# A change to a kernel

A Trainium2 kernel in Tile for eight cores. Each change is traced through the code before it is run; then its result is given, and at the end why.

## The inputs

From the reference program:

~~~python
kernel_name = 'mk_xattn_ffn_d1_seqx_r4_b8bc81'
~~~

The reference program's inputs, by name, type and shape, before any split over the cores:

~~~text
x: bfloat16 [8, 112, 1024]
ctx_4096: bfloat16 [8, 375, 1024]
L0_xattn_Wq: bfloat16 [1024, 4096]
L0_xattn_Wk: bfloat16 [1024, 512]
L0_xattn_Wv: bfloat16 [1024, 512]
L0_xattn_Wo: bfloat16 [4096, 1024]
L0_ffn_gate_w: bfloat16 [1024, 8]
L0_ffn_up_w: bfloat16 [1024, 2048]
L0_ffn_down_w: bfloat16 [2048, 1024]
L0_ffn_fc1_w: bfloat16 [1024, 512]
L0_ffn_fc2_w: bfloat16 [512, 1024]
L0_ffn_expert_w: bfloat16 [512, 512]
L0_ffn_ln_gamma: bfloat16 [1024]
L0_ffn_ln_beta: bfloat16 [1024]
~~~

## The kernel

This version passes the check below.

~~~python
import contextlib
import ml_dtypes
import numpy as np
import concourse.bass as bass
import concourse.tile as tile
from concourse import mybir
from concourse.libnrt import (
    PhysicalAddress,
    TRN2_NUM_CORES_PER_NODE,
    get_dma_mask_from_physical,
    logical_to_physical_core_id,
)
from concourse.kernels.custom_comms.operand import DstId, remote_transfer
BF = mybir.dt.bfloat16
F32 = mybir.dt.float32
ACTF = mybir.ActivationFunctionType
ALU = mybir.AluOpType
AX = mybir.AxisListType
D = 1024
NT = 112
NC_ = 375
KV = NT + NC_
KVP = 512
H2 = NT // 2
EPS = 1e-5
XPAD = 384
LAP = XPAD - NC_
CN = (128, 128, 128, KV - XPAD)
NDT = 20
def input_shard_spec():
    pair = ("core_a", "core_b")
    return {
        "x": (pair, None, None),
        "ctx_4096": (pair, None, None),
        "L0_xattn_Wq": (None, "hbm"),
        "L0_xattn_Wk": (None, "hbm"),
        "L0_xattn_Wv": (None, "hbm"),
        "L0_xattn_Wo": ("hbm", None),
    }
def _arm_info(arm):
    rank = arm.logical % 8
    first = arm.logical - rank
    phys = [
        logical_to_physical_core_id(
            (first + r) % TRN2_NUM_CORES_PER_NODE, arm.node_id_4, trn_type="TRN2"
        )
        for r in range(8)
    ]
    return rank, phys
def _engines(ps, pd, n=16):
    mask = get_dma_mask_from_physical(ps, pd)
    mine = [e for e in range(16) if mask >> e & 1][:n]
    return sum(1 << e for e in mine), len(mine)
def kernel(tc, ins, outs):
    nc = tc.nc
    x_in, ctx_in = ins["x"], ins["ctx_4096"]
    wq_in, wk_in, wv_in, wo_in = (ins["L0_xattn_" + n] for n in ("Wq", "Wk", "Wv", "Wo"))
    f = {n: ins["L0_ffn_" + n] for n in ("gate_w", "up_w", "down_w", "fc1_w", "fc2_w", "expert_w", "ln_gamma", "ln_beta")}
    out = outs[0]
    ET = mybir.EngineType
    ident_d = nc.inline_tensor(np.eye(128).astype(ml_dtypes.bfloat16), name="ident_table")
    nc.scalar.preload_act_table_set("natural_log_exp_and_others")
    with (
        tc.sbuf_pool(name="w", bufs=1) as wp,
        tc.sbuf_pool(name="work", bufs=2) as sp,
        tc.psum_pool(name="psc", bufs=2) as p_sc,
        tc.psum_pool(name="ppt", bufs=2) as p_pt,
        tc.psum_pool(name="pav", bufs=1) as p_av,
        tc.psum_pool(name="pmm", bufs=3) as p_mm,
        tc.tile_pool(name="dram", bufs=1, space=bass.MemoryType.DRAM) as dp,
    ):
        def pers(name, shape, dt=BF, tag=None):
            return wp.tile(shape, dt, name=name, tag=tag or name)
        ident = pers("ident", [128, 128])
        ones = pers("ones", [128, 128])
        onesm = pers("onesm", [128, 128])
        xin = pers("xin", [NT, 2, D])
        wkv = pers("wkv", [128, 2, 8, 256], tag="WKV")
        wk, wv = wkv[:, 0], wkv[:, 1]
        wq = [pers("wq0", [128, 8, 1024], tag="W1"), pers("wq1", [128, 8, 1024], tag="W2")]
        wo = [pers("wo0", [128, 16, 512]), pers("wo1", [128, 16, 512])]
        up = [pers("up0", [128, 8, 1024]), pers("up1", [128, 8, 1024])]
        hTb = [pers("hT0", [128, 8, XPAD], tag="HT0"), pers("hT1", [128, 8, XPAD + 16])]
        ctxs = [[(0, 128), (128, 128), (256, NC_ - 256)],
                [(0, 128 - LAP), (128 - LAP, 128), (256 - LAP, 128)]]
        hT = [[h[:, :, o + a:o + a + n] for a, n in cx] for h, o, cx in zip(hTb, (0, LAP), ctxs)]
        xT = pers("xT", [128, 8, 2, NT])
        q0 = pers("q0", [128, 2, 8, NT])
        q1 = pers("q1", [128, 2, 2, 8, H2])
        kT = [pers("kT_0", [128, 2, KV]), pers("kT_1", [128, 2, KV])]
        v = [pers("v_0", [128, 4, 256]), pers("v_1", [128, 4, 256])]
        a0 = pers("a0", [128, 16, NT])
        a1 = pers("a1", [128, 2, 2, 8, H2])
        part = [pers(f"part{t}", [128, 8, H2]) for t in range(2)]
        recv = [pers(f"recv{t}", [128, 8, H2]) for t in range(2)]
        own0 = pers("own0", [128, 8, H2], F32)
        probs = [pers(f"probs{i}", [128, KVP]) for i in range(6)]
        gamma = pers("gamma", [H2, D])
        beta = pers("beta", [H2, D])
        epst = pers("epst", [128, 1], F32)
        gate = pers("gate", [128, 8, 8])
        exw = pers("exw", [128, 4, 512])
        HALVES, WHOLE = [slice(0, 512), slice(512, D)], [slice(0, D)]
        groups = [(0, 0, H2, WHOLE), (1, 0, H2, HALVES)]
        gath = [[dp.tile([8, g[2], p.stop - p.start], BF, name=f"gath{i}{j}") for j, p in enumerate(g[3])]
                for i, g in enumerate(groups)]
        dma = nc.sync.dma_start
        wkr = wk_in.rearrange("(k p) n -> p k n", p=128)
        adma = nc.scalar.dma_start
        rows = ctx_in.rearrange("b s d -> (b s) d")
        def ctx_load(b, c):
            r0 = c * 128 + b * (2 * NC_ - XPAD)
            nc.sync.dma_start_transpose(out=hTb[b][:, :, c * 128:(c + 1) * 128], in_=rows[r0:r0 + 128, :])
        ctx_load(0, 0)
        adma(out=wk, in_=wkr)
        pid = nc.sync.partition_id()
        own = (pid & 1) * H2
        oth = H2 - own
        dma(out=xin[0:H2], in_=x_in[:, bass.ds(oth, H2), :].rearrange("b s d -> s b d"))
        dma(out=xin[H2:NT], in_=x_in[:, bass.ds(own, H2), :].rearrange("b s d -> s b d"))
        ctx_load(0, 1)
        ctx_load(0, 2)
        ctx_load(1, 0)
        dma(out=ident[:], in_=ident_d[:])
        dma(out=wv, in_=wv_in.rearrange("(k p) n -> p k n", p=128))
        ctx_load(1, 1)
        ctx_load(1, 2)
        pid_a = nc.scalar.partition_id()
        wqv = wq_in.rearrange("(k p) n -> p k n", p=128)
        for i in range(4):
            dma(out=wq[0][:, :, i * 256:(i + 1) * 256], in_=wqv[:, :, i * 256:(i + 1) * 256])
        nc.vector.memset(probs[0][:], 0.0)
        nc.gpsimd.memset(epst[:], EPS)
        nc.gpsimd.memset(ones[:], 1.0)
        nc.gpsimd.memset(onesm[:], 1.0 / D)
        for t in probs[1:]:
            nc.gpsimd.memset(t[:, KV:KVP], 0.0)
        mm = nc.tensor.matmul
        def rstd_of(mv, n):
            rstd = sp.tile([n, 1], F32, name="rstd", tag="rstd")
            nc.scalar.activation(rstd[:], mv[:, 1:2], ACTF.Ln, bias=epst[0:n], scale=1.0)
            nc.scalar.activation(rstd[:], rstd[:], ACTF.Exp, scale=-0.5)
            return rstd
        def aggr(st, n):
            mv = sp.tile([n, 2], F32, name="mv", tag="mv")
            nc.vector.bn_aggr(mv[:], st[:].rearrange("p a b -> p (a b)"))
            return mv
        xn, ln1 = [], {}
        def ln1_stats(b):
            st = sp.tile([NT, 2, 6], F32, name="st", tag="bnst")
            for i in range(2):
                nc.vector.bn_stats(st[:, i, :], xin[:, b, i * 512:(i + 1) * 512])
            ln1[b] = aggr(st, NT)
        def ln1_stats_act(b):
            junk = sp.tile([NT, D], BF, name="junk", tag="xn", bufs=3)
            sums = sp.tile([NT, 2], F32, name="sums", tag="sums")
            nc.scalar.activation(junk[:], xin[:, b, :], ACTF.Copy, accum_out=sums[:, 0:1])
            nc.scalar.activation(junk[:], xin[:, b, :], ACTF.Square, accum_out=sums[:, 1:2])
            mv = sp.tile([NT, 2], F32, name="mv", tag="mv")
            sq = sp.tile([NT, 1], F32, name="msq", tag="msq")
            nc.vector.tensor_scalar(mv[:], sums[:], 1.0 / D, None, op0=ALU.mult)
            nc.vector.tensor_tensor(sq[:], mv[:, 0:1], mv[:, 0:1], op=ALU.mult)
            nc.vector.tensor_tensor(mv[:, 1:2], mv[:, 1:2], sq[:], op=ALU.subtract)
            nc.vector.tensor_scalar(mv[:, 1:2], mv[:, 1:2], 0.0, None, op0=ALU.max)
            ln1[b] = mv
        def ln1_norm(b):
            mv = ln1[b]
            rstd = rstd_of(mv, NT)
            t = sp.tile([NT, D], BF, name=f"xn{b}", tag="xn", bufs=3)
            nc.vector.tensor_scalar(t[:], xin[:, b, :], mv[:, 0:1], rstd[:], op0=ALU.subtract, op1=ALU.mult)
            xn.append(t)
        evac_turn = [0]
        early = [True]
        def evac(dst, src):
            evac_turn[0] ^= 1
            if evac_turn[0] or early[0]:
                nc.scalar.copy(dst, src)
            else:
                nc.vector.tensor_copy(dst, src)
        def x_transpose(b):
            def go():
                ps = p_mm.tile([128, 8, 128], BF, name="tps", tag="mm")
                for k in range(8):
                    nc.tensor.transpose(ps[:, k, 0:NT], xn[b][:, k * 128:(k + 1) * 128], ident[0:NT, 0:NT])
                if b == 0:
                    nc.vector.tensor_copy(xT[:, :, b, :], ps[:, :, 0:NT])
                    nc.vector.tensor_copy(hTb[0][:, :, NC_:XPAD], ps[:, :, 0:LAP])
                else:
                    nc.scalar.copy(xT[:, :, b, :], ps[:, :, 0:NT])
                    nc.scalar.copy(hTb[1][:, :, XPAD:XPAD + LAP], ps[:, :, 0:LAP])
            return go
        def k_ctx(b, c):
            def go():
                ps = p_mm.tile([128, 2, 128], F32, name="kps", tag="mm")
                a, n = ctxs[b][c]
                for h in range(2):
                    for k in range(8):
                        mm(ps[:, h, 0:n], wk[:, k, h * 128:(h + 1) * 128], hT[b][c][:, k, :], start=(k == 0), stop=(k == 7))
                evac(kT[b][:, :, a:a + n], ps[:, :, 0:n])
            return go
        def k_x(h):
            def go():
                ps = p_mm.tile([128, 2, NT], F32, name="kxps", tag="mm")
                for k in range(8):
                    mm(ps[:].rearrange("p b n -> p (b n)"), wk[:, k, h * 128:(h + 1) * 128],
                       xT[:, k].rearrange("p b n -> p (b n)"), start=(k == 0), stop=(k == 7))
                nc.vector.tensor_copy(kT[0][:, h, NC_:KV], ps[:, 0, :])
                nc.scalar.copy(kT[1][:, h, NC_:KV], ps[:, 1, :])
            return go
        def v_proj(b, c):
            def go():
                ps = p_mm.tile([128, 512], F32, name="vps", tag="mm")
                n = CN[c]
                for k in range(8):
                    if c == 3:
                        lhs = xT[:, k, b, NT - n:NT]
                    else:
                        lhs = hTb[b][:, k, b * LAP + c * 128:b * LAP + (c + 1) * 128]
                    mm(ps[0:n, 0:256], lhs, wv[:, k, :], start=(k == 0), stop=(k == 7))
                evac(v[b][0:n, c, :], ps[0:n, 0:256])
            return go
        SC = float(1.0 / np.sqrt(128.0))
        def q_proj(kv, g):
            def go():
                ps = p_mm.tile([128, 2, 2, NT], F32, name="qps", tag="mm")
                for i in range(2):
                    for k in range(8):
                        mm(ps[:, i].rearrange("p b n -> p (b n)"), wq[kv][:, k, (g + i) * 128:(g + i + 1) * 128],
                           xT[:, k].rearrange("p b n -> p (b n)"), start=(k == 0), stop=(k == 7))
                nc.vector.tensor_scalar(q0[:, kv, g:g + 2, :], ps[:, :, 0, :], SC, None, op0=ALU.mult)
                nc.scalar.mul(
                    q1[:, kv, :, g:g + 2, :].rearrange("p t g n -> p g t n"),
                    ps[:, :, 1, :].rearrange("p g (t n) -> p g t n", t=2), SC)
            return go
        def q_early(g):
            def go():
                ps = p_mm.tile([128, 2, 168], F32, name="qps", tag="mm")
                for i in range(2):
                    for k in range(8):
                        mm(ps[:, i], wq[1][:, k, (g + i) * 128:(g + i + 1) * 128],
                           xT[:, k].rearrange("p b n -> p (b n)")[:, 0:168], start=(k == 0), stop=(k == 7))
                nc.vector.tensor_scalar(q0[:, 1, g:g + 2, :], ps[:, :, 0:NT], SC, None, op0=ALU.mult)
                nc.scalar.mul(q1[:, 1, 0, g:g + 2, :], ps[:, :, NT:168], SC)
            return go
        def q_late(g):
            def go():
                ps = p_mm.tile([128, 4, H2], F32, name="qps", tag="mm")
                for i in range(4):
                    for k in range(8):
                        mm(ps[:, i], wq[1][:, k, (g + i) * 128:(g + i + 1) * 128], xT[:, k, 1, H2:NT],
                           start=(k == 0), stop=(k == 7))
                nc.scalar.mul(q1[:, 1, 1, g:g + 4, :], ps[:], SC)
            return go
        chunks = []
        for kv in range(2):
            qf = q0[:, kv].rearrange("p g n -> p (g n)")
            af = a0[:, kv * 8:(kv + 1) * 8, :].rearrange("p g n -> p (g n)")
            for j in range(7):
                chunks.append((0, kv, 128, qf[:, j * 128:(j + 1) * 128], af[:, j * 128:(j + 1) * 128]))
        for js in (range(4), range(4, 7)):
            for kv in range(2):
                qf = q1[:, kv].rearrange("p t g n -> p (t g n)")
                af = a1[:, kv].rearrange("p t g n -> p (t g n)")
                for j in js:
                    chunks.append((1, kv, 128, qf[:, j * 128:(j + 1) * 128], af[:, j * 128:(j + 1) * 128]))
        NCH = len(chunks)
        state, sums_of = {}, {}
        ris = pers("ris", [128, NCH], F32)
        def stage_s(i):
            b, kv, m, q, _ = chunks[i]
            ps = p_sc.tile([128, 512], F32, name="sps", tag="sc")
            mm(ps[0:m, 0:KV], q, kT[b][:, kv, :], start=True, stop=True)
            nm = sp.tile([128, 1], F32, name="nm", tag="nm", bufs=4)
            nc.vector.tensor_reduce(nm[0:m], ps[0:m, 0:KV], axis=AX.X, op=ALU.max, negate=True)
            pr = probs[i % 6]
            rs = sp.tile([128, 1], F32, name="rs", tag="rs", bufs=4)
            nc.scalar.activation(pr[0:m, 0:KV], ps[0:m, 0:KV], ACTF.Exp, bias=nm[0:m], scale=1.0, accum_out=rs[0:m])
            ri = ris[:, i:i + 1]
            nc.vector.reciprocal(ri[0:m], rs[0:m])
            sums_of[i] = ri
            if i < NDT:
                nc.vector.tensor_scalar(pr[:, 0:KV], pr[:, 0:KV], ri, None, op0=ALU.mult)
                pt = sp.tile([128, 4, 128], BF, name="ptd", tag="ptd", bufs=5)
                nc.sync.dma_start_transpose(out=pt[:], in_=pr[:])
                state[i] = pt
                return
            dg = sp.tile([128, 128], BF, name="dg", tag="dg", bufs=4)
            nc.vector.tensor_scalar(dg[0:m, 0:m], ident[0:m, 0:m], ri[0:m], None, op0=ALU.mult)
            state[i] = (pr, dg)
        def stage_t(i):
            b, kv, m, _, _ = chunks[i]
            pr, dg = state.pop(i)
            ps = p_pt.tile([128, 4, 128], F32, name="ptps", tag="pt")
            for c in range(4):
                mm(ps[:, c, 0:m], pr[0:m, c * 128:(c + 1) * 128], dg[0:m, 0:m], start=True, stop=True)
            pt = sp.tile([128, 4, 128], BF, name="pt", tag="pt", bufs=3)
            nc.scalar.copy(pt[:, :, 0:m], ps[:, :, 0:m])
            state[i] = pt
        def stage_v(i):
            b, kv, m, _, dst = chunks[i]
            pt = state.pop(i)
            pl, tg = (p_pt, "pt") if i < NDT - 2 and i % 3 else (p_av, "av")
            ps = pl.tile([128, 128], F32, name="avps", tag=tg)
            for c in range(4):
                n = CN[c]
                mm(ps[:, 0:m], v[b][0:n, c, kv * 128:(kv + 1) * 128], pt[0:n, c, 0:m], start=(c == 0), stop=(c == 3))
            if i < NDT:
                nc.scalar.copy(dst, ps[:, 0:m])
            else:
                nc.vector.tensor_copy(dst, ps[:, 0:m])
        wo_t = {}
        def wo_both(c):
            def go():
                if c % 4 == 0:
                    wo_t[0] = p_mm.tile([128, 4, NT], F32, name="wops", tag="mm")
                ps = wo_t[0]
                for h in range(16):
                    mm(ps[:, c % 4, :], wo[c // 4][:, h, (c % 4) * 128:(c % 4 + 1) * 128], a0[:, h, :],
                       start=(h == 0), stop=False, skip_group_check=True)
                mm(ps[:, c % 4, H2:NT], xin[:, 0, c * 128:(c + 1) * 128], ident[0:NT, H2:NT],
                   start=False, stop=True, skip_group_check=True)
                if c % 4 == 3:
                    nc.vector.tensor_copy(part[0][:, c - 3:c + 1, :], ps[:, :, 0:H2])
                    nc.scalar.copy(own0[:, c - 3:c + 1, :], ps[:, :, H2:NT])
            return go
        def wo_peer(c):
            def go():
                if c == 0:
                    wo_t[1] = p_mm.tile([128, 8, H2], F32, name="wop", tag="mm")
                ps = wo_t[1]
                for h in range(16):
                    mm(ps[:, c, :], wo[c // 4][:, h, (c % 4) * 128:(c % 4 + 1) * 128], a1[:, h // 8, 0, h % 8, :],
                       start=(h == 0), stop=(h == 15))
                if c == 7:
                    evac(part[1][:], ps[:])
            return go
        ffn = {0: {}, 1: {}}
        ffw = {}
        def wo_own(cs, hs):
            def go():
                if 2 not in wo_t:
                    wo_t[2] = p_mm.tile([128, 8, H2], F32, name="woo", tag="mm")
                ps = wo_t[2]
                for c in cs:
                    for h in hs:
                        mm(ps[:, c, :], wo[c // 4][:, h, (c % 4) * 128:(c % 4 + 1) * 128], a1[:, h // 8, 1, h % 8, :],
                           start=(h == 0 and c == 0), stop=False, skip_group_check=True)
                    if 15 in hs:
                        mm(ps[:, c, :], xin[:, 1, c * 128:(c + 1) * 128], ident[0:NT, H2:NT],
                           start=False, stop=True, skip_group_check=True)
                if 15 in hs and 7 in cs:
                    S = ffn[1]
                    S["x2"] = sp.tile([128, 8, H2], BF, name="x2", tag="x2")
                    S["sq"] = sp.tile([128, 8, H2], BF, name="sq", tag="sq")
                    nc.vector.tensor_tensor(S["x2"][:], ps[:], recv[1][:], op=ALU.add)
                    nc.vector.tensor_tensor(S["sq"][:], S["x2"][:], S["x2"][:], op=ALU.mult)
            return go
        def x2_first():
            S = ffn[0]
            S["x2"] = sp.tile([128, 8, H2], BF, name="x2", tag="x2")
            S["sq"] = sp.tile([128, 8, H2], BF, name="sq", tag="sq")
            nc.gpsimd.tensor_tensor(S["x2"][:], own0[:], recv[0][:], op=ALU.add)
            nc.vector.tensor_tensor(S["sq"][:], S["x2"][:], S["x2"][:], op=ALU.mult)
        def ln2(t):
            S = ffn[t]
            def go():
                ps = p_mm.tile([128, 2, H2], F32, name="lnps", tag="mm")
                for i, s in enumerate((S["x2"], S["sq"])):
                    for k in range(8):
                        mm(ps[:, i, :], onesm[:], s[:, k, :], start=(k == 0), stop=(k == 7))
                mean = sp.tile([128, H2], F32, name="mean", tag="mean")
                var = sp.tile([128, H2], F32, name="var", tag="var")
                yc = sp.tile([128, 8, H2], F32, name="yc", tag="yc", bufs=1)
                nc.vector.tensor_copy(mean[:], ps[:, 0, :])
                nc.vector.tensor_tensor(var[:], mean[:], mean[:], op=ALU.mult)
                nc.vector.tensor_tensor(var[:], ps[:, 1, :], var[:], op=ALU.subtract)
                nc.vector.tensor_scalar(var[:], var[:], 0.0, None, op0=ALU.max)
                nc.scalar.activation(var[:], var[:], ACTF.Ln, bias=epst[:], scale=1.0)
                nc.scalar.activation(var[:], var[:], ACTF.Exp, scale=-0.5)
                nc.vector.tensor_tensor(yc[:], S["x2"][:], mean[:].unsqueeze(1).to_broadcast([128, 8, H2]), op=ALU.subtract)
                S["yT"] = sp.tile([128, 8, H2], BF, name="yT", tag="yT")
                nc.vector.tensor_tensor(S["yT"][:], yc[:], var[:].unsqueeze(1).to_broadcast([128, 8, H2]), op=ALU.mult)
            return go
        tail = [{} for _ in groups]
        def x2_rows(gi):
            t, lo, n, _ = groups[gi]
            G = tail[gi]
            def unit(i):
                def go():
                    if "xb" not in G:
                        G["xb"] = sp.tile([n, D], BF, name="xb", tag="xn", bufs=3)
                    ps = p_sc.tile([n, 512], F32, name="x2ps", tag="sc")
                    for c in range(4):
                        mm(ps[:, c * 128:(c + 1) * 128], ffn[t]["x2"][:, i * 4 + c, lo:lo + n], ident[:], start=True, stop=True)
                    nc.vector.tensor_tensor(G["xb"][:, HALVES[i]], ps[:], beta[0:n, HALVES[i]], op=ALU.add)
                return go
            return [unit(i) for i in range(2)]
        def ffn_units(t):
            S = ffn[t]
            def gate_u():
                ps = p_mm.tile([H2, 8], F32, name="gps", tag="mm")
                for k in range(8):
                    mm(ps[:], S["yT"][:, k, :], gate[:, k, :], start=(k == 0), stop=(k == 7))
                top = sp.tile([H2, 8], F32, name="top", tag="top")
                nc.vector.max(top[:], ps[:])
                rw = sp.tile([H2, 1], F32, name="rw", tag="rw")
                nc.vector.tensor_tensor(rw[:], top[:, 0:1], top[:, 1:2], op=ALU.add)
                dg = sp.tile([H2, H2], BF, name="rwd", tag="rwd")
                nc.vector.tensor_scalar(dg[:], ident[0:H2, 0:H2], rw[:], None, op0=ALU.mult)
                S["dg"] = dg
            def fc1_u():
                ps = p_mm.tile([128, 4, H2], F32, name="f1ps", tag="mm")
                for m in range(4):
                    for k in range(8):
                        mm(ps[:, m, :], ffw["fc1"][:, k, m * 128:(m + 1) * 128], S["yT"][:, k, :], start=(k == 0), stop=(k == 7))
                z = sp.tile([128, 4, H2], BF, name="z", tag="z")
                nc.scalar.copy(z[:], ps[:])
                S["z"] = z
            hid = S["hid"] = sp.tile([128, 16, H2], BF, name="hid", tag="hid")
            def up_u(j):
                def go():
                    ps = p_mm.tile([128, 4, H2], F32, name="ups", tag="mm")
                    for m in range(4):
                        for k in range(8):
                            lo = (j % 2) * 512 + m * 128
                            mm(ps[:, m, :], up[j // 2][:, k, lo:lo + 128], S["yT"][:, k, :],
                               start=(k == 0), stop=(k == 7))
                    r = sp.tile([128, 4, H2], BF, name="relu", tag="relu")
                    nc.scalar.activation(r[:], ps[:], ACTF.Relu)
                    nc.vector.tensor_tensor(hid[:, j * 4:(j + 1) * 4, :], r[:], r[:], op=ALU.mult)
                return go
            def bc_u():
                ps = p_mm.tile([128, H2], F32, name="bcps", tag="mm")
                mm(ps[:], ones[0:H2, :], S["dg"][:], start=True, stop=True)
                bc = sp.tile([128, H2], F32, name="bc", tag="bc")
                nc.vector.tensor_copy(bc[:], ps[:])
                S["bc"] = bc
            def ex_u():
                ps = p_mm.tile([128, 4, H2], F32, name="exps", tag="mm")
                for m in range(4):
                    for k in range(4):
                        mm(ps[:, m, :], exw[:, k, m * 128:(m + 1) * 128], S["z"][:, k, :], start=(k == 0), stop=(k == 3))
                e = sp.tile([128, 4, H2], BF, name="ex", tag="ex")
                nc.vector.tensor_tensor(e[:], ps[:], S["bc"][:].unsqueeze(1).to_broadcast([128, 4, H2]), op=ALU.mult)
                S["ex"] = e
            return dict(gate=gate_u, fc1=fc1_u, up=[up_u(j) for j in range(4)], bc=bc_u, ex=ex_u)
        def tail_units(gi):
            t, lo, n, _ = groups[gi]
            S, G = ffn[t], tail[gi]
            last = gi == len(groups) - 1
            pool, tag = (p_sc, "sc") if gi == 1 else (p_pt, "pt")
            def down_u(c):
                def go(middle=None):
                    q = c // 2
                    if c % 2 == 0 or last and c == 7:
                        G["dps"] = p_mm.tile([128, 2, n], F32, name="dps", tag="mm")
                    ps = G["dps"]
                    for i in range(16):
                        if i == 8 and middle:
                            middle()
                        mm(ps[:, c % 2, :], ffw[f"down{c // 4}"][:, i, (c % 4) * 128:(c % 4 + 1) * 128], S["hid"][:, i, lo:lo + n],
                           start=(i == 0), stop=False)
                    for i in range(4):
                        mm(ps[:, c % 2, :], ffw["fc2"][:, i, c * 128:(c + 1) * 128], S["ex"][:, i, lo:lo + n], start=False, stop=(i == 3))
                    if last and c >= 6:
                        if c == 6:
                            G["sT", q] = sp.tile([128, 2, n], BF, name="sT", tag="sT", bufs=4)
                            nc.scalar.copy(G["sT", q][:, 0, :], ps[:, 0, :])
                        else:
                            nc.vector.tensor_copy(G["sT", q][:, 1, :], ps[:, 1, :])
                    elif c % 2:
                        sT = sp.tile([128, 2, n], BF, name="sT", tag="sT", bufs=4)
                        nc.scalar.copy(sT[:], ps[:])
                        G["sT", q] = sT
                return go
            if last:
                where = [(0, 512), (512, 384), (896, 128)]
            else:
                where = [(0, 512), (512, 512)]
            def back_u(j):
                c0, w = where[j]
                def go():
                    if j == 0:
                        G["st"] = sp.tile([n, len(where), 6], F32, name="fst", tag=f"fst{gi}")
                    pl, tg = (p_av, "av") if last and j == 2 else (pool, tag)
                    ps = G["fin", j] = pl.tile([n, 512], F32, name="finps", tag=tg)
                    for c in range(c0 // 128, (c0 + w) // 128):
                        mm(ps[:, c * 128 - c0:(c + 1) * 128 - c0], G["sT", c // 2][:, c % 2, :], ident[:], start=True, stop=True)
                    nc.vector.bn_stats(G["st"][:, j, :], ps[:, 0:w])
                return go
            def fin_u():
                mv = aggr(G["st"], n)
                rstd = rstd_of(mv, n)
                nmr = sp.tile([n, 1], F32, name="nmr", tag="nmr")
                u = sp.tile([n, D], BF, name="u", tag="nrm")
                r = G["res"] = sp.tile([n, D], BF, name="res", tag="res")
                if last:
                    lo, hi = HALVES
                    ngm = sp.tile([n, 1], F32, name="ngm", tag="ngm")
                    nc.vector.tensor_scalar(ngm[:], mv[:, 0:1], -1.0, None, op0=ALU.mult)
                    nc.vector.scalar_tensor_tensor(u[:, lo], G["fin", 0][:], mv[:, 0:1], gamma[0:n, lo], op0=ALU.subtract, op1=ALU.mult)
                    nc.scalar.activation(nmr[:], ngm[:], ACTF.Identity, scale=rstd[:])
                    (c1, w1), (c2, w2) = where[1:]
                    nc.scalar.activation(u[:, c1:c1 + w1], G["fin", 1][:, 0:w1], ACTF.Identity, bias=nmr[:], scale=rstd[:])
                    nc.vector.tensor_scalar(u[:, lo], u[:, lo], rstd[:], None, op0=ALU.mult)
                    nc.vector.tensor_tensor(r[:, lo], u[:, lo], G["xb"][:, lo], op=ALU.add)
                    nc.vector.tensor_scalar(u[:, c2:c2 + w2], G["fin", 2][:, 0:w2], mv[:, 0:1], rstd[:], op0=ALU.subtract, op1=ALU.mult)
                    nc.vector.tensor_tensor(u[:, hi], u[:, hi], gamma[0:n, hi], op=ALU.mult)
                    nc.vector.tensor_tensor(r[:, hi], u[:, hi], G["xb"][:, hi], op=ALU.add)
                else:
                    nc.vector.scalar_tensor_tensor(nmr[:], mv[:, 0:1], -1.0, rstd[:], op0=ALU.mult, op1=ALU.mult)
                    for i, h in enumerate(HALVES):
                        nc.scalar.activation(u[:, h], G["fin", i][:], ACTF.Identity, bias=nmr[:], scale=rstd[:])
                    for i, h in enumerate(HALVES):
                        e = nc.vector if i else nc.gpsimd
                        e.tensor_tensor(u[:, h], u[:, h], gamma[0:n, h], op=ALU.mult)
                        e.tensor_tensor(r[:, h], u[:, h], G["xb"][:, h], op=ALU.add)
            return [down_u(c) for c in range(8)], [back_u(j) for j in range(len(where))], fin_u
        GROUPS = [list(range(8))]
        POOL = [mybir.EngineType.Pool]
        NARMS = 4 * TRN2_NUM_CORES_PER_NODE
        coll = contextlib.ExitStack()
        cc = []
        def open_collective():
            cc.append(coll.enter_context(tc.collective(
                replica_groups=GROUPS, shared_outs=[r[:] for r in recv] + [g[:] for gt in gath for g in gt], sems=6)))
        def send_peer(t):
            tcc = cc[0]
            for arm in tc.SwitchCoreId(POOL, n=NARMS):
                rank, phys = _arm_info(arm)
                pd = phys[rank ^ 1]
                mask, n = _engines(phys[rank], pd)
                pa = PhysicalAddress.from_phys(pd)
                tcc.remote_dma_fused([remote_transfer(
                    dst_ids=[DstId(rid=arm.pa.rid, pnc=pa.pnc)], dma_engine_mask=mask,
                    remote_sem=tcc.sems[t].sem, src=part[t][:].rearrange("p a b -> p (a b)"),
                    dst=recv[t][:].rearrange("p a b -> p (a b)"))])
                tcc.wait_inc(tcc.sems[t], n, acquire=[recv[t][:]])
        def send_out(gi):
            tcc = cc[0]
            t, lo, n, pieces = groups[gi]
            res = tail[gi]["res"]
            for arm in tc.SwitchCoreId(POOL, n=NARMS):
                rank, phys = _arm_info(arm)
                for i, p in enumerate(pieces):
                    sem = tcc.sems[2 + gi + i]
                    if rank == 0:
                        total = sum(_engines(phys[r], phys[0])[1] for r in range(1, 8))
                        tcc.wait_inc(sem, total, acquire=[gath[gi][i][:]])
                    else:
                        mask, ne = _engines(phys[rank], phys[0])
                        pa = PhysicalAddress.from_phys(phys[0])
                        tcc.remote_dma_fused([remote_transfer(
                            dst_ids=[DstId(rid=arm.pa.rid, pnc=pa.pnc)], dma_engine_mask=mask,
                            remote_sem=sem.sem, src=res[:, p], dst=gath[gi][i][rank, :, :])])
            nc.sync.dma_start(out=out[t, lo:lo + n, :], in_=res[:])
            ov = out[:].rearrange("(k b) s d -> b k s d", b=2)
            for i, p in enumerate(pieces):
                gv = gath[gi][i][:].rearrange("(k h) s d -> h k s d", h=2)
                nc.sync.dma_start(out=ov[t, :, H2 + lo:H2 + lo + n, p], in_=gv[1], cond=(pid == 0))
                if gi == 0:
                    nc.sync.dma_start(out=ov[t, 1:4, lo:lo + n, p], in_=gv[0, 1:4], cond=(pid == 0))
                else:
                    nc.scalar.dma_start(out=ov[t, 1:4, lo:lo + n, p], in_=gv[0, 1:4], cond=(pid_a == 0))
        with tc.manual_schedule(engines={ET.PE, ET.Activation, ET.DVE, ET.SP}):
            wps = p_mm.tile([128, 512], F32, name="wps", tag="mm")
            def warm(n):
                for _ in range(n):
                    mm(wps[:], probs[0][:, 0:128], probs[0][:], start=True, stop=True)
            warm(10)
            ln1_stats(0)
            k_ctx(0, 0)()
            ln1_stats_act(1)
            ln1_norm(0)
            ln1_norm(1)
            warm(3)
            k_ctx(0, 1)()
            k_ctx(0, 2)()
            k_ctx(1, 0)()
            x_transpose(0)()
            x_transpose(1)()
            v_proj(0, 0)()
            v_proj(0, 1)()
            pieces = []
            def later(tile_, rows_, cols, src):
                def go(after=None, pool=False):
                    t, view = tile_(), src()
                    dst = t[:, rows_, cols]
                    if after is not None:
                        (nc.gpsimd if pool else nc.vector).tensor_copy(dst[0:1, 0, 0:1], after)
                    (nc.gpsimd.dma_start if pool else dma)(out=dst, in_=view)
                pieces.append(go)
            def made(name, shape, tag):
                if name not in ffw:
                    ffw[name] = pers(name, shape, tag=tag)
                return ffw[name]
            def weight(tile_, src, nk, step, col0, ncol):
                for k in range(0, nk, step):
                    later(tile_, slice(k, k + step), slice(0, ncol),
                          lambda k=k: src.rearrange("(k p) n -> p k n", p=128)[:, k:k + step, col0:col0 + ncol])
            for i in range(4):
                later(lambda: wq[1], slice(0, 8), slice(i * 256, (i + 1) * 256),
                      lambda i=i: wqv[:, :, 1024 + i * 256:1024 + (i + 1) * 256])
            for i in range(2):
                weight(lambda i=i: wo[i], wo_in, 16, 2, i * 512, 512)
            weight(lambda: made("fc1", [128, 8, 512], "HT0"), f["fc1_w"], 8, 2, 0, 512)
            weight(lambda: gate, f["gate_w"], 8, 8, 0, 8)
            for i in range(2):
                weight(lambda i=i: up[i], f["up_w"], 8, 1, i * 1024, 1024)
            weight(lambda: exw, f["expert_w"], 4, 2, 0, 512)
            weight(lambda: made("down0", [128, 16, 512], "W1"), f["down_w"], 16, 2, 0, 512)
            weight(lambda: made("fc2", [128, 4, 1024], "WKV"), f["fc2_w"], 4, 1, 0, 1024)
            for i in range(2):
                for k in (0, 8):
                    later(lambda: made("down1", [128, 16, 512], "W2"), slice(k, k + 8), slice(i * 256, (i + 1) * 256),
                          lambda i=i, k=k: f["down_w"].rearrange("(k p) n -> p k n", p=128)[:, k:k + 8, 512 + i * 256:768 + i * 256])
            for p in pieces[:4]:
                p()
            del pieces[:4]
            early[0] = False
            for h in range(2):
                k_x(h)()
            v_proj(0, 2)()
            v_proj(0, 3)()
            for g in range(0, 4, 2):
                q_proj(0, g)()
        with tc.manual_schedule(engines={ET.PE, ET.SP, ET.Pool}):
            B0 = 14
            fills = {i: [] for i in range(NCH + 3)}
            def spread(units, lo, hi):
                n = hi - lo
                for j, u in enumerate(units):
                    fills[lo + j * n // len(units)].append(u)
            f0 = ffn_units(0)
            f1 = ffn_units(1)
            spread([q_proj(0, 4), q_proj(0, 6), q_early(0), q_early(2), k_ctx(1, 1), q_early(4), k_ctx(1, 2),
                    q_early(6)] + [v_proj(1, c) for c in range(4)], 0, 18)
            fills[18] += [q_late(0)]
            spread([wo_both(c) for c in range(8)] + [q_late(4)], 19, 25)
            spread([wo_peer(c) for c in range(8)], 25, 30)
            fills[29] += [ln2(0)]
            fills[30] += [wo_own(range(4), range(13))]
            for s in range(NCH + 3):
                if s < NCH:
                    stage_s(s)
                fl = fills[s]
                for u in fl[:len(fl) // 2]:
                    u()
                if NDT <= s - 2 < NCH:
                    stage_t(s - 2)
                for u in fl[len(fl) // 2:]:
                    u()
                if 0 <= s - 5 < NDT:
                    stage_v(s - 5)
                if NDT <= s - 3 < NCH:
                    stage_v(s - 3)
                for _ in range(1 if s < NDT and s % 2 == 0 or NDT <= s < NDT + 5 else 2):
                    if s < NDT:
                        pieces.pop(0)(sums_of[s][0:1], pool=True)
                    elif s < NCH:
                        pieces.pop(0)(sums_of[s][0:1])
                    else:
                        pieces.pop(0)(chunks[s - 3][4][0:1, 0:1])
                if s == 24:
                    dma(out=gamma[:], in_=f["ln_gamma"][:].unsqueeze(0).to_broadcast([H2, D]))
                    dma(out=beta[:], in_=f["ln_beta"][:].unsqueeze(0).to_broadcast([H2, D]))
                if s == NDT + 2:
                    settled = sp.tile([128, 1], BF, name="settled", tag="settled", bufs=1)
                    nc.gpsimd.tensor_copy(settled[:], chunks[NDT - 3][4][:, 127:128])
                    open_collective()
                if s == NDT + 4:
                    send_peer(0)
                    x2_first()
                if s == 30:
                    send_peer(1)
        with tc.manual_schedule(engines={ET.PE}):
            wo_own(range(4, 8), range(13))()
            wo_own(range(8), range(13, 16))()
            f0["fc1"]()
            f0["gate"]()
            for p in pieces:
                p(ffn[1]["x2"][0:1, 0, 0:1])
            f0["up"][0]()
            f0["up"][1]()
            ln2(1)()
            for u in (f0["up"][2], f0["up"][3], f0["bc"], f0["ex"]):
                u()
            dn, bk, fin = tail_units(0)
            dn[0]()
            dn[1]()
            f1["gate"]()
            f1["fc1"]()
            f1["up"][0]()
            dn[2]()
            dn[3]()
            f1["bc"]()
            dn[4]()
            bk[0]()
            for c in range(5, 8):
                dn[c]()
            for u in x2_rows(0):
                u()
            f1["up"][1]()
            bk[1]()
            f1["up"][2]()
            f1["up"][3]()
            f1["ex"]()
            for u in x2_rows(1):
                u()
            dn, bk, fin1 = tail_units(1)
            dn[0]()
            fin()
            send_out(0)
            for c in range(1, 5):
                dn[c]()
            bk[0]()
            dn[5]()
            dn[6]()
            dn[7](middle=bk[1])
            bk[2]()
        with tc.manual_schedule(engines={ET.PE, ET.Activation, ET.DVE}):
            fin1()
        with tc.manual_schedule(engines={ET.PE}):
            send_out(1)
            coll.close()
~~~

## The check

Each version is built for the chip and then run in the instruction-level simulator with its race detector on. The run must end, and the outputs must be finite and agree with the reference within bounds. A version can fail by a data race, a semaphore race, a deadlock, NaN or inf, wrong values, a read of memory that it has not written, or a refusal by the build. The simulator fills memory that was never written with NaN and refuses most reads of bytes that still belong to an earlier tile. Tile gives a tile its slot at its first write; tiles of one tag take their slots in the order in which the code first writes them, while other ready work may be reordered; a deadlock over slots is found when the kernel is built. The race detector takes semaphore waits and drains, with what follows from them, as order. Queue order serves between TensorE's matmuls and transposes, except in the row-tile case below; on another engine it does not order a compute instruction's write after an earlier compute instruction's read, whatever the distance. It also counts as data races, when nothing orders them, two engines on one PSUM bank and 32-partition quadrant, reads included; two matmuls from different row tiles of one tiling mode into one bank and quadrant; and two Pool instructions in which different Q7 cores both read or both write the same 16 partitions, the cores being counted from each operand's start partition. A wait on an engine's compute instruction covers its earlier compute instructions. Most reads of SBUF or PSUM bytes last written under another tensor's name are refused, padding included.

## Change 1, to the kernel above

~~~diff
--- before.py
+++ after.py
@@ -26,7 +26,7 @@
 XPAD = 384
 LAP = XPAD - NC_
 CN = (128, 128, 128, KV - XPAD)
-NDT = 20
+NDT = 22
 def input_shard_spec():
     pair = ("core_a", "core_b")
     return {
@@ -304,7 +304,7 @@
             for c in range(4):
                 n = CN[c]
                 mm(ps[:, 0:m], v[b][0:n, c, kv * 128:(kv + 1) * 128], pt[0:n, c, 0:m], start=(c == 0), stop=(c == 3))
-            if i < NDT:
+            if i < NDT - 4:
                 nc.scalar.copy(dst, ps[:, 0:m])
             else:
                 nc.vector.tensor_copy(dst, ps[:, 0:m])
@@ -636,9 +636,8 @@
             spread([q_proj(0, 4), q_proj(0, 6), q_early(0), q_early(2), k_ctx(1, 1), q_early(4), k_ctx(1, 2),
                     q_early(6)] + [v_proj(1, c) for c in range(4)], 0, 18)
             fills[18] += [q_late(0)]
-            spread([wo_both(c) for c in range(8)] + [q_late(4)], 19, 25)
-            spread([wo_peer(c) for c in range(8)], 25, 30)
-            fills[29] += [ln2(0)]
+            spread([wo_both(c) for c in range(6)] + [q_late(4)] + [wo_both(c) for c in (6, 7)], 19, 27)
+            spread([wo_peer(c) for c in range(8)], 27, 31)
             fills[30] += [wo_own(range(4), range(13))]
             for s in range(NCH + 3):
                 if s < NCH:
@@ -675,6 +674,7 @@
                     send_peer(1)
         with tc.manual_schedule(engines={ET.PE}):
             wo_own(range(4, 8), range(13))()
+            ln2(0)()
             wo_own(range(8), range(13, 16))()
             f0["fc1"]()
             f0["gate"]()
~~~

### Trace

1. Hunks in order.
 - `NDT` 20→22: every `NDT` test in `stage_s`, `stage_v` and the main loop; tags `ptd`, `dg`, `pt`, `av`.
 - `stage_v`: the evacuation of chunks 18–21 is by VectorE; destination `a1`.
 - Fills: `wo_both`, `q_late(4)` and `wo_peer` respaced; `ln2(0)` leaves `fills[29]`; tag `mm`.
 - `ln2(0)()` is called between two `wo_own` calls; tags `mm`, `mean`, `var`, `yc`, `yT`.

2. Chunks: 14 of batch 0, then 8, then 6, so `NCH` = 28. Chunks 14–17 are kv0 j0–3, 18–21 kv1 j0–3, 22–24 kv0 j4–6, 25–27 kv1 j4–6. Chunks 20 and 21 now take the DMA transpose: `probs[2]` and `probs[3]`, normalised over 0:487, with columns 487:512 set to zero at the start. The next writers are chunks 26 and 27, tracked by Tile. All bytes transposed are written.

3. Does `ptd` with 5 slots jam? Transpose 20 needs the slot of chunk 15, freed by `stage_v(15)` at s=20; transpose 21 that of 16 at s=21. PE does not wait on these transposes before those steps. SP alone waits, so no cycle.

4. Which state does `stage_v` pop? `s - 5 < 22` gives 19 at s=24, 20 at 25, 21 at 26. `stage_t` starts with 22 at s=24; `s - 3` gives 22 at 25, 23 at 26, 27 at 30. Each chunk is popped once in the right form. At s=24 `stage_t(22)` takes one `pt` bank and `stage_v(19)` (19%3=1) the other; chunks 20 up use `av`, one slot in turn, freed by the VectorE copy. A PSUM-to-SBUF copy is legal on VectorE.

5. Fills. Nine units over 19..27: offsets j*8//9 give 19,19,20,21,22,23 for c=0..5, `q_late(4)` at 24, c=6 at 25, c=7 at 26. `a0` is complete at s=18. Chunk 26 is the first that reads q heads 4–7 of kv1, t=1 (columns 640–768, head 4 at 672), at s=26: `q_late(4)` precedes it. Chunk 25 ends at column 640, covered by `q_late(0)`.

6. Is `part[0]` written before `send_peer(0)`? That is s=`NDT + 4`=26, and `wo_both(7)` runs in the fills of s=26, ahead of the send at the end of the trip. `own0` is also written before `x2_first`. This closes by position.

7. `wo_peer`: eight over 27..31 gives 27,27,28,28,29,29,30,30. It reads t=0, columns 0–447 of both kv, chunks 14–21; the last, 21, lands at s=26. `wo_peer(7)` at s=30 writes `part[1]` before `send_peer(1)`. `wo_own` at s=30 reads heads up to 12, columns up to 728, chunk 26, stored at s=29.

8. Tag `mm`, three slots: wops at 19 and 22, q at 24, wop at 27, woo at 30, then lnps. At lnps only woo is open; wop is released by `evac(part[1][:], ps[:])`. Does lnps disturb the open woo sum? By the Trainium skill's PSUM page a first matmul clears bits in its own bank only, and lnps has another bank. The c=4..7 wops group split by `q_late` is likewise in its own bank.

9. Does `ln2(0)` have its input? `x2_first` at s=26 wrote `S["x2"]` and `S["sq"]`; `fc1` reads `yT` after. PE waits there for `recv[0]`, but the peers' sends need only earlier PE work, and `part[1]` too is earlier. No cross-core cycle.

10. Pieces: 55 after the deletion. Pops: 33 for s<22, 5 for 22–26, 8 for 27–30: 46. Nine remain, the first being the last `down0` piece, issued in the tail before `dn[0]`. Markers at s=28–30 read chunks 25–27, each stored in that same trip just before. At s=20 and 21 the marker and DMA move to Pool, starting at partition 0; `up1` has its own slot.

11. `settled` at s=24 reads chunk 19, stored at s=24 just above. Transposes 20 and 21 may still be open when the collective opens. The Trainium skill's hang page warns of a transpose with remote writes in flight; Tile serialises transposes against remote sends, and they precede the send in code. The peer's incoming write follows the s=26 work on its side; chunks 18 and 19 stood at the same relative distance before.

12. No fault found. The riskiest new access is the read of `part[0]` by the send at s=26, closed by `wo_both(7)` falling on 26 in the fills; next is the transposes near the collective. Expected to pass.

Verdict before the run: it passes the check (chance of passing: 87 in 100).

### Result

The version passed the check.

## Why change 1 passed

A near version read memory that it had not written, or went out of bounds:

~~~text
concourse.bass_interp.WorkerFailure: Worker process crashed during simulation: 1 (exit code 1), 2 (exit code 1), 3 (exit code 1), 4 (exit code 1), 5 (exit code 1), 6 (exit code 1), 7 (exit code 1), 8 (exit code 1)
Worker 1 raised RuntimeError: Attempt to read data for sbuf tensor q1_130 (id: 21) accessed memory that's partially uninitialized
(The other workers' errors are in this exception's `raised`, and on stderr.)
~~~

From that version to this one:

~~~diff
--- before.py
+++ after.py
@@ -637,5 +637,5 @@
                     q_early(6)] + [v_proj(1, c) for c in range(4)], 0, 18)
             fills[18] += [q_late(0)]
-            spread([wo_both(c) for c in range(8)] + [q_late(4)], 19, 27)
+            spread([wo_both(c) for c in range(6)] + [q_late(4)] + [wo_both(c) for c in (6, 7)], 19, 27)
             spread([wo_peer(c) for c in range(8)], 27, 31)
             fills[30] += [wo_own(range(4), range(13))]
~~~

The deciding place is `q_late(4)`. It writes heads 4–7 of `q1[:, 1, 1, g:g + 4, :]`, and chunk 26 (kv 1, j 5) reads columns 640:768. Columns t=1 start at 448, so head 4 starts at 672. Chunk 26 therefore needs head 3's last 32 columns from `q_late(0)` and 96 columns from `q_late(4)`. Within a trip, `stage_s(s)` runs before any fill, so `q_late(4)` must sit in trip 25 or earlier.

`spread(..., 19, 27)` places unit j of nine at 19 + 8j//9. In the passing line `q_late(4)` is unit 6 and lands on 24. In the near version it is unit 8 and lands on 26, behind `stage_s(26)`. PE is under `manual_schedule`, so the code order stands. The matmul reads 640:672 written and 672:768 unwritten, which matches "partially uninitialized" on `q1_130`. The message does not name the instruction, but only `stage_s` reads `q1`, and chunk 26 is the only such read that stands ahead of a writer of its columns, so it is the reader. The check's rule against reading unwritten memory decides.

The kernel before the change had `q_late(4)` as unit 8 over 19..25, which is trip 24, so the shorter span protected it. The move also puts `wo_both(7)` at 26 (25 in the near version), still ahead of `send_peer(0)` at the end of that trip.

The trace in hindsight. The forecast was right. Step 5 decided it: it put `q_late(4)` at 24, named chunk 26 as first reader of head 4 at column 672, and compared the two trips. The near version's message confirms that this was the live risk. The recounts hold: fills 19,19,20,21,22,23,24,25,26; 55 pieces, 46 popped, 9 left, the first of them the last `down0` piece.

The result settles the slot and `ln2(0)` doubts of steps 3, 8 and 9 for the simulator. Step 11's doubt about transposes 20 and 21 near a peer's incoming write stays open for the chip (not run). Its appeal to the earlier relative distance is not an ordering.

To carry over. When fill units are respaced over a longer span, recompute the trip of every producer among them and compare it with its first reader, counting whether the reader's stage runs before the fills in that same trip.
